# A change to a kernel

A Trainium2 kernel in raw Bass. Each change is traced through the code before it is run; then its result is given, and at the end why.

## The inputs

From the reference program:

~~~python
kernel_name = 'mk_cond_seq_d4_seqx_r8_fd9f0c'
~~~

The reference program's inputs, by name, type and shape:

~~~text
x: float32 [32, 32, 128]
condB_theta: float32 [32]
condB_phi: float32 [32]
itok_B_34_63: int32 [32]
fside_Bx16xSxS_0: float32 [32, 16, 32, 32]
itok_B_0_15: int32 [32]
condB_gatescore: float32 [32]
mask_Bx1xSxS_bk0: bool [32, 1, 32, 32]
L1_cond_W_ada: float32 [128, 256]
L1_cond_b_ada: float32 [256]
L1_cond_Wq: float32 [128, 128]
L1_cond_bq: float32 [128]
L1_cond_Wk: float32 [128, 128]
L1_cond_bk: float32 [128]
L1_cond_Wv: float32 [128, 128]
L1_cond_bv: float32 [128]
L1_cond_Wo: float32 [128, 128]
L1_cond_bo: float32 [128]
L1_cond_W1: float32 [128, 512]
L1_cond_b1: float32 [512]
L1_cond_W2: float32 [512, 128]
L1_cond_b2: float32 [128]
L1_cond_g2: float32 [128]
L1_cond_beta2: float32 [128]
L2_cond_down_W: float32 [32, 128]
L2_cond_down_b: float32 [32]
L2_cond_up_W: float32 [128, 32]
L2_cond_up_b: float32 [128]
L2_cond_expert_W: float32 [16, 32, 32]
L2_cond_expert_b: float32 [16, 32]
L2_cond_domain_emb: float32 [16, 32]
L2_cond_ln_gamma: float32 [128]
L2_cond_ln_beta: float32 [128]
L3_cond_Wq: float32 [128, 128]
L3_cond_bq: float32 [128]
L3_cond_Wk: float32 [128, 128]
L3_cond_bk: float32 [128]
L3_cond_Wv: float32 [128, 128]
L3_cond_bv: float32 [128]
L3_cond_Wo: float32 [128, 128]
L3_cond_bo: float32 [128]
L3_cond_W1: float32 [128, 512]
L3_cond_b1: float32 [512]
L3_cond_W2: float32 [512, 128]
L3_cond_b2: float32 [128]
L3_cond_gamma1: float32 [128]
L3_cond_beta1: float32 [128]
L3_cond_gamma2: float32 [128]
L3_cond_beta2: float32 [128]
~~~

## The kernel

This version passes the check below. Parts that the changes do not touch are left out, as marked.

~~~python
from contextlib import ExitStack
import numpy as np
import concourse.bass as bass
from concourse import mybir
F32 = mybir.dt.float32
BF16 = mybir.dt.bfloat16
I32 = mybir.dt.int32
U8 = mybir.dt.uint8
ALU = mybir.AluOpType
ACT = mybir.ActivationFunctionType
AX = mybir.AxisListType
B, S, D, F, H = 32, 32, 128, 512, 16
DH = D // H
P = 128
CHUNKS = 4
HB = B // CHUNKS
TOK = HB * S
TILES = TOK // P
TB = P // S
G = D // 32
J = 32 // DH
FC = F // P
A, E = 32, 16
EPS = 1e-5
MASKED = -1e30
MAGIC = 12582912.0
TWO_PI_HI = 6.28125
TWO_PI_LO = 2 * np.pi - TWO_PI_HI
PI_BELOW = 3.1415925
NSTAT = 6
LAYER_STEPS = ["transposes_in", "features_in", "project_qk", "residual_in", "spread_k", "spread_q", "scores",
# ... lines 32 to 35 left out
ADAPTER_STEPS = ["adapter_transposes", "adapter_residual", "adapter_features", "adapter_down",
                 "adapter_gelu", "adapter_expert", "adapter_bias", "adapter_up", "adapter_out",
                 "adapter_rstd", "adapter_norm", "rstd_in3", "norm_in3"]
STEPS = [(name, 1) for name in ["rotate", "rstd_in1", "modulate", "mask_bias"] + LAYER_STEPS] \
    + [(name, 2) for name in ADAPTER_STEPS] + [(name, 3) for name in LAYER_STEPS]
TURNS = "00000101010101201201201201230123012301230123012301230123012301230123012301230123012301230123012301230123012301230123012301230123012301230123012301230123012301230123012301230123012301230123012301230123012301230123012301230123012301230123012301230123012301230123123123123123232323233333"
COLS = {}
# ... lines 43 to 47 left out
NCOLS = sum(w for _, w in COLS.values())
ROWS = ["ada_scale", "ada_shift", "bo1", "b21", "up_b", "ln_g", "ln_b", "bo3", "b23"]
CONSTS = {}
# ... lines 51 to 55 left out
NCONSTS = sum(w for _, w in CONSTS.values())
# ... lines 57 to 59 left out
    def put(name, value):
        at, width = CONSTS[name]
        c[:, at:at + width] = value
# ... lines 63 to 76 left out
def cond_seq(nc, x, fside, mask, cols, rows, consts, w_ada, w1, w3, experts, up_wT, scalars, steps,
             domains, out):
    with ExitStack() as ctx:
        def sb(name, shape, dt=F32):
            return ctx.enter_context(nc.sbuf_tensor(name, shape, dt))
        def sem(name):
            return ctx.enter_context(nc.semaphore(name))
        cols_sb = sb("cols_sb", [P, NCOLS])
        rows_sb = sb("rows_sb", [P, len(ROWS), D])
# ... lines 86 to 88 left out
        expert_sb = sb("expert_sb", [E + 1, A * A + 2 * A])
# ... lines 90 to 94 left out
        def col(name):
            at, width = COLS[name]
            return cols_sb[:, at:at + width]
        def row(name):
            return rows_sb[:, ROWS.index(name), :]
        def const(name, rows_=P):
            at, width = CONSTS[name]
            return const_sb[0:rows_, at:at + width]
        ident = const("ident")
        wq, wk, wv, wo, wf1, wf2 = ({} for _ in range(6))
        for layer in (1, 3):
# ... lines 106 to 116 left out
        ada_seq = sb("ada_seq", [P, 2 * D])
        of_token = sb("of_token", [P, B, S])
        hot = sb("hot", [E + 1, 6, B])
        wselT = sb("wselT", [A, B, A])
        ebias = sb("ebias", [A, B])
# ... lines 122 to 127 left out
        def each(name, shape, dt=F32):
            return [sb(f"{name}_{c}", shape, dt) for c in range(CHUNKS)]
# ... lines 130 to 154 left out
        ps = [ctx.enter_context(nc.psum_tensor(f"ps_{c}", [P, 4 * TOK], F32)) for c in range(CHUNKS)]
        def slot(c, i, width=TOK):
            return ps[c][:, i * TOK:i * TOK + width]
        def slot_tiles(c, i):
            return slot(c, i).rearrange("p (t n) -> p t n", t=TILES)
        (consts_in, cols_in, rows_in, wada_in, small_in, steps_in, up_in, expert_in, mask_in, out_done) = (
            sem(n) for n in ("consts_in", "cols_in", "rows_in", "wada_in", "small_in", "steps_in", "up_in",
                             "expert_in", "mask_in", "out_done"))
        w_in = {1: sem("w1_in"), 3: sem("w3_in")}
        x_in = [sem("x_in_0"), sem("x_in_rest")]
        bias_in = [sem(f"bias_in_{c}") for c in range(CHUNKS)]
        (pool_setup, angles_set, sin_set, rot_spread, rot_set, emb_angle, emb_silu, emb_set,
         dve_steps, hot_set, sel_made, sel_set, bo_made, bo_set, small_set, ada_made, seq_made) = (
            sem(n) for n in ("pool_setup", "angles_set", "sin_set", "rot_spread", "rot_set", "emb_angle",
                             "emb_silu", "emb_set", "dve_steps", "hot_set", "sel_made",
                             "sel_set", "bo_made", "bo_set", "small_set", "ada_made", "seq_made"))
        def per_chunk(name):
            return [sem(f"{name}_{c}") for c in range(CHUNKS)]
        (bias_masked, modulated, transposed, feat_ready, stats_done, scale_made, normed, projected,
         k_spread, q_spread, v_spread, scored, softmax_steps, subtracted, exped, prob_T, ctx_made, recip_made, ctx_ready,
         tokens_made, mid_ready, res_b_ready, mid_b_ready, ffn1_made, ffn_act, post_ready,
         adapter_made, down_act, adapter_steps, gated) = (
            per_chunk(n) for n in ("bias_masked", "modulated", "transposed", "feat_ready", "stats_done",
                                   "scale_made", "normed", "projected", "k_spread", "q_spread", "v_spread", "scored",
                                   "softmax_steps", "subtracted", "exped", "prob_T", "ctx_made", "recip_made",
                                   "ctx_ready", "tokens_made", "mid_ready", "res_b_ready", "mid_b_ready",
                                   "ffn1_made", "ffn_act", "post_ready", "adapter_made", "down_act",
                                   "adapter_steps", "gated"))
        def upto(layer, count, each_layer):
            return (layer // 2) * each_layer + count
        TRANSPOSE = {"in1": 1, "mid1": 2, "adapter": 3, "in3": 4, "mid3": 5}
        PRODUCT = {"attn1": 1, "ffn1": 2, "up": 3, "attn3": 4, "ffn3": 5}
        NORM = {"in1": 0, "mid1": 1, "adapter": 2, "in3": 3, "mid3": 4}
        NORMED = {"mid1": 1, "in3": 2, "mid3": 3}
        MIDDLE = {"mid1": 1, "adapter": 2, "mid3": 3}
        STAT_STEPS = 2 * TILES + 1
        def rows_of(tensor, c, b0=0, b1=HB):
            return tensor[c][:, b0:b1].rearrange("p b g s -> p (b g) s")
        def score_rows(c, b0=0, b1=HB):
            return ps[c][:, b0 * P:b1 * P].rearrange("p (n s) -> p n s", s=S)
        def peaks(c, b0=0, b1=HB):
            return peak[c][:, b0:b1, :].rearrange("p b g -> p (b g)").unsqueeze(2)\
                .to_broadcast([P, (b1 - b0) * G, S])
        LAST = CHUNKS - 1
        experts_ps, ebias_ps = ps[LAST][0:A, 0:A * B], slot(2, 2, B)
        seq_ps = slot(2, 0)
        rot_ps, bo1_ps, bo3_ps = slot(1, 2, B // TB * 9), slot(0, 2, D), slot(0, 1, D)
        SOFTMAX_STEPS = {1: 3, 3: 2}
        SUB = HB // 2
        def run_steps(parts):
            done = [0] * CHUNKS
            for c in map(int, TURNS):
                name, layer = STEPS[done[c]]
                done[c] += 1
                if name in parts:
                    parts[name](layer, c)
        block = ctx.enter_context(nc.Block())
        @block.sync
        def _(sp):
            sp.dma_start(scalar_sb[:, :, :], scalars).then_inc(small_in, 16)
            sp.dma_start(const_sb[:, :], consts).then_inc(consts_in, 16)
            sp.dma_start(steps_sb[:, :], steps.partition_broadcast(P)).then_inc(steps_in, 16)
            sp.dma_start(xin[0][:, :, :], x[:, 0:TILES, :]).then_inc(x_in[0], 16)
            sp.dma_start(wada_sb[:, :], w_ada).then_inc(wada_in, 16)
            sp.dma_start(rows_sb[:, :, :], rows.partition_broadcast(P)).then_inc(rows_in, 16)
            sp.dma_start(cols_sb[:, :], cols).then_inc(cols_in, 16)
            sp.dma_start(w_sb[1][:, :], w1).then_inc(w_in[1], 16)
            for c in range(1, CHUNKS):
                sp.dma_start(xin[c][:, :, :], x[:, c * TILES:(c + 1) * TILES, :]).then_inc(x_in[1], 16)
            for c in range(CHUNKS):
                b0, b1 = c * HB, (c + 1) * HB
                sp.dma_start(bias[:, b0:b1], fside[:, b0:b1]).then_inc(bias_in[c], 16)
            sp.dma_start(w_sb[3][:, :], w3).then_inc(w_in[3], 16)
            for c in range(CHUNKS):
                sp.wait_ge(gated[c], TILES)
                dst = out.rearrange("(u b) s d -> (b s) u d", b=TB)[:, c * TILES:(c + 1) * TILES, :]
                sp.dma_start(dst, post[c][:, :, :]).then_inc(out_done, 16)
            sp.wait_ge(out_done, 16 * CHUNKS)
        @block.gpsimd
        def _(pool):
            pool.memset(half_pow[:, :], -0.5).then_inc(pool_setup, 1)
            pool.memset(emb[:, B:P], 0.0).then_inc(pool_setup, 1)
            pool.wait_ge(consts_in, 16)
            pool.tensor_copy(of_token[:, :, :], ident[:, 0:B].unsqueeze(2).to_broadcast([P, B, S])).then_inc(pool_setup, 1)
            for c in range(CHUNKS):
                pool.memset(vs[c][:, :, :, :], 0.0).then_inc(pool_setup, 1)
            def norm_scale(which, c):
                pool.wait_ge(stats_done[c], (NORM[which] + 1) * STAT_STEPS)
                pool.tensor_tensor(rstd[c][:, :], rstd[c][:, :], half_pow[:, :], ALU.pow).then_inc(scale_made[c], 1)
            def mask_bias(c):
                b0, b1 = c * HB, (c + 1) * HB
                pool.wait_ge(mask_in, 16 * J)
                pool.tensor_scalar(mask_f[:, b0:b1, :], mask_u8[:, b0:b1, :], MASKED, None,
                                   ALU.mult).then_inc(bias_masked[c], 1)
                pool.wait_ge(bias_masked[c], 1)
                pool.wait_ge(bias_in[c], 16)
                for b in range(b0, b1, 4):
                    pool.tensor_tensor(bias[:, b:b + 4], bias[:, b:b + 4],
                                       mask_f[:, b:b + 4, :].unsqueeze(2).to_broadcast([P, 4, G, S]),
                                       ALU.add).then_inc(bias_masked[c], 1)
            def add_row(dst, src, what):
                return pool.tensor_tensor(dst, src, what.unsqueeze(1).to_broadcast([P, TILES, D]), ALU.add)
            def residual_in(layer, c):
                pool.wait_ge(bo_set, layer // 2 + 1)
                if layer == 1:
                    pool.wait_ge(modulated[c], 4 + 2 * TILES)
                else:
                    pool.wait_ge(adapter_steps[c], 1 + 2 * TILES)
                add_row(res_b[c][:, :, :], res[c][:, :, :], bo_all[:, layer // 2, :]).then_inc(res_b_ready[c], 1)
            def residual_mid(layer, c):
                pool.wait_ge(mid_ready[c], MIDDLE[f"mid{layer}"])
                pool.wait_ge(rows_in, 16)
                add_row(mid_b[c][:, :, :], mid[c][:, :, :], row(f"b2{layer}")).then_inc(mid_b_ready[c], 1)
                if layer == 3:
                    t0 = c * TILES
                    gate = rot[:, t0:t0 + TILES, 8:9].to_broadcast([P, TILES, D])
                    for n, (what, op) in enumerate([(res[c][:, :, :], ALU.subtract), (gate, ALU.mult),
                                                    (res[c][:, :, :], ALU.add)]):
                        pool.wait_ge(mid_b_ready[c], upto(3, n + 1, 1))
                        pool.tensor_tensor(mid_b[c][:, :, :], mid_b[c][:, :, :], what,
                                           op).then_inc(mid_b_ready[c], 1)
            def subtract(layer, c):
                if layer == 1:
                    pool.wait_ge(softmax_steps[c], SOFTMAX_STEPS[1] - 1)
                    pool.tensor_tensor(rows_of(sc, c, SUB), rows_of(sc, c, SUB), peaks(c, SUB),
                                       ALU.subtract).then_inc(subtracted[c], 1)
            def residual_adapter(c):
                pool.wait_ge(post_ready[c], 1)
                add_row(post_b[c][:, :, :], post[c][:, :, :], row("up_b")).then_inc(post_ready[c], 1)
            run_steps({
                "rstd_in1": lambda layer, c: norm_scale("in1", c), "mask_bias": lambda layer, c: mask_bias(c),
# ... lines 286 to 291 left out
        def _(sca):
            sca.dma_start(domain_sb[:, :], domains.partition_broadcast(E + 1)).then_inc(expert_in, 16)
            sca.dma_start(expert_sb[0:E, :], experts).then_inc(expert_in, 16)
            at = CONSTS["ident"][0]
            sca.dma_start(expert_sb[E:E + 1, 0:A * A].rearrange("p (o a) -> p o a", o=A),
# ... lines 297 to 299 left out
            sca.activation(rot4[:, :, 0:8], angle[:, :, :], ACT.Sin).then_inc(sin_set, 1)
            sca.wait_ge(emb_angle, 1)
            sca.activation(emb_t[:, :], emb_e[:, :], ACT.Sin).then_inc(sin_set, 1)
            sca.wait_ge(sin_set, 2)
            sca.activation(emb[:, 0:B], emb_t[:, :], ACT.Silu).then_inc(emb_silu, 1)
            for j in range(J):
                sca.dma_start(mask_u8[j * S:(j + 1) * S, :, :], mask).then_inc(mask_in, 16)
            sca.dma_start(up_sb[:, :], up_wT).then_inc(up_in, 16)
            sca.preload_act_table_set("natural_log_exp_and_others")
            sca.wait_ge(sel_made, 1)
            sca.copy(wselT[:, :, :].rearrange("a b o -> a o b"),
                     experts_ps.rearrange("a (o b) -> a o b", b=B)).then_inc(sel_set, 1)
            sca.copy(ebias[:, :], ebias_ps[0:A, :]).then_inc(sel_set, 1)
            def features(which, c, at_slot, affine=None):
                sca.wait_ge(transposed[c], TRANSPOSE[which])
                sca.wait_ge(cols_in, 16)
                if affine:
                    ins = sca.activation(feat[c][:, :], slot(c, at_slot), ACT.Identity, scale=col(affine[0]),
                                         bias=col(affine[1]))
                else:
                    ins = sca.activation(feat[c][:, :], slot(c, at_slot), ACT.Copy)
                ins.then_inc(feat_ready[c], 1)
            def features_in(layer, c):
                features(f"in{layer}", c, 3, ("gin3", "bin3") if layer == 3 else None)
            def features_mid(layer, c):
                features(f"mid{layer}", c, 0, (f"g{layer}", f"beta{layer}"))
            def spread_q(layer, c):
                sca.wait_ge(small_set, 2)
                sca.wait_ge(projected[c], upto(layer, 2, 3))
                for j in range(J):
                    sca.activation(qs[c][:, :, j, :], slot(c, 0).rearrange("p (b s) -> p b s", b=HB),
                                   ACT.Identity, scale=const("qspread")[:, j:j + 1],
                                   bias=qbias[:, layer // 2, j:j + 1]).then_inc(q_spread[c], 1)
            def spread_v(layer, c):
                sca.wait_ge(projected[c], upto(layer, 3, 3))
                sca.wait_ge(pool_setup, c + 4)
                for j in range(J):
                    src = slot(c, 1)[j * 32:(j + 1) * 32, :].rearrange("p (n d) -> p n d", d=DH)
                    dst = vs[c][j * 32:(j + 1) * 32].rearrange("p b g f -> p (b g) f")
                    sca.copy(dst[:, :, j * DH:(j + 1) * DH], src).then_inc(v_spread[c], 1)
            def exps(layer, c):
                sca.wait_ge(softmax_steps[c], upto(layer, SOFTMAX_STEPS[layer], SOFTMAX_STEPS[1]))
                if layer == 1:
                    sca.wait_ge(subtracted[c], 1)
                sca.activation(rows_of(sc, c), rows_of(sc, c), ACT.Exp).then_inc(exped[c], 1)
            def recip(layer, c):
                sca.wait_ge(ctx_made[c], upto(layer, 1, 2))
                sca.activation(rsum[c][:, :], slot(c, 2), ACT.Ln).then_inc(recip_made[c], 1)
                sca.wait_ge(recip_made[c], upto(layer, 1, 2))
                sca.activation(rsum[c][:, :], rsum[c][:, :], ACT.Exp, scale=-1.0).then_inc(recip_made[c], 1)
            def gelu(layer, c):
                func = ACT.Gelu_apprx_sigmoid if layer == 1 else ACT.Gelu
                for i in range(FC):
                    sca.wait_ge(ffn1_made[c], upto(layer, 2 * (i // 2) + 2, FC))
                    sca.activation(act[c][:, i, :], slot(c, i), func,
                                   bias=col(f"b1{layer}")[:, i:i + 1]).then_inc(ffn_act[c], 1)
            def adapter_gelu(c):
                sca.wait_ge(adapter_made[c], 1)
                sca.activation(hid[c], slot(c, 0)[0:A, :], ACT.Gelu,
                               bias=col("down_b")[0:A, :]).then_inc(down_act[c], 1)
            run_steps({
                "features_in": features_in, "spread_q": spread_q, "spread_v": spread_v, "exps": exps, "recip": recip,
                "features_mid": features_mid, "gelu": gelu,
                "adapter_features": lambda layer, c: features("adapter", c, 3),
                "adapter_gelu": lambda layer, c: adapter_gelu(c)})
        @block.tensor
        def _(pe):
            def transpose_tiles(which, src, c, at_slot):
                for t in range(TILES):
                    last = pe.transpose(slot(c, at_slot)[:, t * P:(t + 1) * P], src[c][:, t, :], ident)
                last.then_inc(transposed[c], 1)
            pe.wait_ge(consts_in, 16)
            pe.wait_ge(sin_set, 1)
            pe.matmul(rot_ps, const("to_tokens", TB),
                      rot4[:, :, :].rearrange("p t c -> p (t c)"), start=True, stop=True).then_inc(rot_spread, 1)
            def choose_experts():
                pe.wait_ge(expert_in, 48)
                pe.wait_ge(hot_set, 1)
                for o in range(A):
                    pe.matmul(experts_ps[:, o * B:(o + 1) * B], expert_sb[:, o * A:(o + 1) * A],
                              hot[:, 5, :], start=True, stop=True)
                pe.matmul(ebias_ps[0:A, :], expert_sb[0:E, A * A:A * A + A], hot[0:E, 5, :], start=True,
                          stop=False)
                pe.matmul(ebias_ps[0:A, :], expert_sb[0:E, A * A + A:A * A + 2 * A], hot[0:E, 1, :],
                          start=False, stop=True).then_inc(sel_made, 1)
            pe.wait_ge(wada_in, 16)
            pe.wait_ge(emb_silu, 1)
            pe.wait_ge(pool_setup, 3)
            pe.matmul(seq_ps, emb[:, :], wada_sb[:, :], start=True, stop=True).then_inc(seq_made, 1)
            pe.wait_ge(emb_set, 1)
            for c in range(CHUNKS):
                if c == LAST:
                    choose_experts()
                    pe.wait_ge(sel_set, 2)
                for t in range(TILES):
                    b0 = c * HB + t * TB
                    last = pe.matmul(ps[c][:, t * 2 * D:(t + 1) * 2 * D],
                                     of_token[:, b0:b0 + TB, :].rearrange("p b s -> p (b s)"),
                                     ada_seq[:, :], start=True, stop=True)
                last.then_inc(ada_made, 1)
            def bv_out(layer, where):
                pe.wait_ge(w_in[layer], 16)
                pe.matmul(where, col(f"bv{layer}").to_broadcast([P, P]), wo[layer], start=True,
                          stop=True).then_inc(bo_made, 1)
            pe.wait_ge(cols_in, 16)
            bv_out(1, bo1_ps)
            def transposes_in(layer, c):
                if layer == 1:
                    pe.wait_ge(modulated[c], 4 + 2 * TILES)
                    pe.wait_ge(rot_set, 1)
                    pe.wait_ge(bo_set, 1)
                else:
                    pe.wait_ge(normed[c], NORMED["in3"] * TILES)
                transpose_tiles(f"in{layer}", res if layer == 1 else norm, c, 3)
            def project_qk(layer, c):
                pe.wait_ge(feat_ready[c], TRANSPOSE[f"in{layer}"])
                for i, w in ((2, wk[layer]), (0, wq[layer])):
                    pe.matmul(slot(c, i), w, feat[c][:, :], start=True, stop=True).then_inc(projected[c], 1)
            def project_v(layer, c):
                pe.wait_ge(softmax_steps[c], 1 if layer == 1 else upto(3, SOFTMAX_STEPS[3], SOFTMAX_STEPS[1]))
                for b in range(HB):
                    for j in range(J):
                        last = pe.matmul(slot(c, 1)[j * 32:(j + 1) * 32, b * 32:(b + 1) * 32],
                                         feat[c][:, b * S:(b + 1) * S],
                                         wv[layer].rearrange("p (g f) -> p g f", g=G)[:, :, j * DH:(j + 1) * DH],
                                         start=True, stop=True)
                last.then_inc(projected[c], 1)
            def scores(layer, c):
                pe.wait_ge(small_set, 3)
                pe.wait_ge(k_spread[c], upto(layer, 1, 1))
                pe.wait_ge(q_spread[c], upto(layer, J, J))
                for b in range(HB):
                    if layer == 3 and b % 4 == 0:
                        pe.matmul(ps[c][:, b * P:(b + 4) * P], ident_b[:, :],
                                  causal_b[:, :].unsqueeze(1).to_broadcast([P, 4 * G, S]), start=True, stop=False)
                    last = pe.matmul(ps[c][:, b * P:(b + 1) * P], qs[c][:, b].rearrange("p j s -> p (j s)"),
                                     ks[c][:, :, b, :], start=(layer == 1),
                                     stop=(layer == 1 or b % 4 == 3))
                last.then_inc(scored[c], 1)
            def context(layer, c):
                pe.wait_ge(prob_T[c], upto(layer, 1, 1))
                pe.wait_ge(v_spread[c], upto(layer, J, J))
                for g in range(G):
                    last = pe.matmul(slot(c, 2)[32 * g:32 * g + 32, :], const("ones_diag"), pt[c][:, :, g, :],
                                     start=True, stop=True)
                last.then_inc(ctx_made[c], 1)
                for b in range(HB):
                    for g in range(G):
                        last = pe.matmul(slot(c, 0)[32 * g:32 * g + 32, b * S:(b + 1) * S],
                                         vs[c][:, b, g, :], pt[c][:, b, g, :], start=True, stop=True)
                last.then_inc(ctx_made[c], 1)
            def attn_out(layer, c):
                pe.wait_ge(ctx_ready[c], upto(layer, 1, 1))
                for t in range(TILES):
                    last = pe.matmul(slot(c, 3)[:, t * D:(t + 1) * D], ctxT[c][:, t * P:(t + 1) * P], wo[layer],
                                     start=True, stop=True)
                last.then_inc(tokens_made[c], 1)
            def transposes_mid(layer, c):
                pe.wait_ge(normed[c], NORMED[f"mid{layer}"] * TILES)
                transpose_tiles(f"mid{layer}", norm, c, 0)
            def ffn_in(layer, c):
                pe.wait_ge(feat_ready[c], TRANSPOSE[f"mid{layer}"])
                for i in range(FC):
                    pe.matmul(slot(c, i), wf1[layer][:, i * P:(i + 1) * P], feat[c][:, :], start=True,
                              stop=True).then_inc(ffn1_made[c], 1)
            def ffn_out(layer, c):
                pe.wait_ge(ffn_act[c], upto(layer, FC, FC))
                for t in range(TILES):
                    for i in range(FC):
                        last = pe.matmul(slot(c, 0)[:, t * D:(t + 1) * D], act[c][:, i, t * P:(t + 1) * P],
                                         wf2[layer][:, i, :], start=(i == 0), stop=(i == FC - 1))
                last.then_inc(tokens_made[c], 1)
            def adapter_transposes(c):
                pe.wait_ge(post_ready[c], 1)
                transpose_tiles("adapter", post, c, 3)
                if c == 0:
                    bv_out(3, bo3_ps)
            def adapter_down(c):
                pe.wait_ge(feat_ready[c], TRANSPOSE["adapter"])
                pe.matmul(slot(c, 0)[0:A, :], col("down_wT"), feat[c][:, :], start=True, stop=True)\
                    .then_inc(adapter_made[c], 1)
            def adapter_expert(c):
                pe.wait_ge(down_act[c], 1)
                for b in range(HB):
                    last = pe.matmul(slot(c, 2)[0:A, b * S:(b + 1) * S], wselT[:, c * HB + b, :],
                                     hid[c][:, b * S:(b + 1) * S], start=True, stop=True)
                last.then_inc(adapter_made[c], 1)
            def adapter_up(c):
                pe.wait_ge(adapter_steps[c], 1)
                pe.wait_ge(up_in, 16)
                for t in range(TILES):
                    last = pe.matmul(slot(c, 0)[:, t * D:(t + 1) * D], hid2[c][:, t * P:(t + 1) * P], up_sb[:, :],
                                     start=True, stop=True)
                last.then_inc(tokens_made[c], 1)
            run_steps({
                "transposes_in": transposes_in, "project_qk": project_qk, "project_v": project_v, "scores": scores, "context": context,
                "attn_out": attn_out, "transposes_mid": transposes_mid, "ffn_in": ffn_in, "ffn_out": ffn_out,
                "adapter_transposes": lambda layer, c: adapter_transposes(c),
                "adapter_down": lambda layer, c: adapter_down(c),
                "adapter_expert": lambda layer, c: adapter_expert(c),
                "adapter_up": lambda layer, c: adapter_up(c)})
        @block.vector
        def _(dve):
            linked = [0]
            def link(ins):
                linked[0] += 1
                ins.then_inc(dve_steps, 1)
                dve.wait_ge(dve_steps, linked[0])
            def reduce_angle(a, t, turns, phase):
                link(dve.tensor_scalar(t, a, 1 / (2 * np.pi), turns, ALU.mult, ALU.add))
                link(dve.tensor_scalar(t, t, MAGIC, None, ALU.add))
                link(dve.tensor_scalar(t, t, -MAGIC, None, ALU.add))
                link(dve.scalar_tensor_tensor(a, t, -TWO_PI_HI, a, ALU.mult, ALU.add))
                link(dve.scalar_tensor_tensor(a, t, -float(TWO_PI_LO), a, ALU.mult, ALU.add))
                link(dve.tensor_scalar(a, a, phase, PI_BELOW, ALU.add, ALU.min))
                return dve.tensor_scalar(a, a, -PI_BELOW, None, ALU.max)
# ... lines 516 to 525 left out
            dve.wait_ge(consts_in, 16)
            dve.wait_ge(steps_in, 16)
            link(dve.tensor_copy(emb_t[:, :], steps_sb[:, :]))
            link(dve.tensor_scalar(emb_e[:, :], emb_t[:, :], 40.0, const("freq"), ALU.mult, ALU.mult))
            reduce_angle(emb_e[:, :], emb_t[:, :], const("turns"), const("phase")).then_inc(emb_angle, 1)
            dve.wait_ge(rows_in, 16)
            link(dve.tensor_scalar(row("ada_scale"), row("ada_scale"), 1.0, None, ALU.add))
            dve.wait_ge(rot_spread, 1)
            dve.tensor_copy(rot[:, :, :].rearrange("p t c -> p (t c)"), rot_ps).then_inc(rot_set, 1)
            dve.wait_ge(seq_made, 1)
            dve.tensor_tensor(ada_seq[:, :], seq_ps, rows_sb[:, 0:2, :].rearrange("p r n -> p (r n)"),
                              ALU.add).then_inc(emb_set, 1)
            def one_hot_domains():
                dve.wait_ge(expert_in, 48)
                link(dve.tensor_copy(hot[:, 0, :], domain_sb[:, :]))
                link(dve.tensor_scalar(hot[:, 2, :], hot[:, 0, :], 0.0, float(E - 1), ALU.max, ALU.min))
                dve.tensor_tensor(hot[:, 3, :], hot[:, 0, :], hot[:, 2, :], ALU.is_equal)
                link(dve.tensor_scalar(hot[:, 1, :], hot[:, 2, :], const("expert_no", E + 1), None, ALU.is_equal))
                link(dve.scalar_tensor_tensor(hot[:, 4, :], hot[:, 1, :], const("row_e", E + 1), hot[:, 3, :],
                                              ALU.subtract, ALU.mult))
                dve.tensor_scalar(hot[:, 5, :], hot[:, 4, :], const("row_e", E + 1), None,
                                  ALU.add).then_inc(hot_set, 1)
            def small_operands():
                dve.wait_ge(cols_in, 16)
                for layer in (1, 3):
                    dve.tensor_scalar(qbias[:, layer // 2, :], const("qspread"), col(f"bq{layer}"), None,
                                      ALU.mult).then_inc(small_set, 1)
                dve.tensor_copy(causal_b[:, :], const("causal"))
                dve.tensor_copy(ident_b[:, :], ident).then_inc(small_set, 1)
            def norm_stats(which, c, src):
                n = NORM[which] * STAT_STEPS
                for t in range(TILES):
                    dve.bn_stats(stats[c][:, t, :], src[c][:, t, :]).then_inc(stats_done[c], 1)
                for t in range(TILES):
                    dve.wait_ge(stats_done[c], n + TILES)
                    dve.bn_aggr(mv[c][:, t, :], stats[c][:, t, :]).then_inc(stats_done[c], 1)
                dve.wait_ge(stats_done[c], n + 2 * TILES)
                dve.tensor_scalar(rstd[c][:, :], mv[c][:, :, 1], EPS, None, ALU.add).then_inc(stats_done[c], 1)
            def norm_apply(which, c, src):
                dve.wait_ge(scale_made[c], NORM[which] + 1)
                for t in range(TILES):
                    dve.tensor_scalar(norm[c][:, t, :], src[c][:, t, :], mv[c][:, t, 0:1], rstd[c][:, t:t + 1],
                                      ALU.subtract, ALU.mult).then_inc(normed[c], 1)
            def rotate(c):
                dve.wait_ge(x_in[min(c, 1)], 16 if c == 0 else 16 * (CHUNKS - 1))
                dve.wait_ge(rot_set, 1)
                t0 = c * TILES
                x4 = xin[c][:, :, :].rearrange("p t (i f) -> p t i f", f=4)
# ... lines 574 to 576 left out
                for i in range(2):
                    dve.tensor_tensor(sin_part[:, :, :, :, i], x5[:, :, :, :, 1 - i],
                                      s4[:, :, :, i].unsqueeze(2).to_broadcast([P, TILES, D // 4, 2]),
                                      ALU.mult).then_inc(modulated[c], 1)
                dve.tensor_tensor(xrot[c][:, :, :].rearrange("p t (i f) -> p t i f", f=4), x4,
                                  rot[:, t0:t0 + TILES, 0:4].unsqueeze(2).to_broadcast([P, TILES, D // 4, 4]),
                                  ALU.mult).then_inc(modulated[c], 1)
                dve.wait_ge(modulated[c], 3)
                dve.tensor_tensor(xrot[c][:, :, :], xrot[c][:, :, :], norm[c][:, :, :], ALU.add).then_inc(modulated[c], 1)
                dve.wait_ge(modulated[c], 4)
                norm_stats("in1", c, xrot)
                if c == 0:
                    one_hot_domains()
                    small_operands()
            def modulate(c):
                dve.wait_ge(ada_made, c + 1)
                dve.wait_ge(scale_made[c], NORM["in1"] + 1)
                ada = ps[c][:, 0:2 * TOK].rearrange("p (t r n) -> p t r n", t=TILES, r=2)
                for t in range(TILES):
                    dve.scalar_tensor_tensor(norm[c][:, t, :], xrot[c][:, t, :], mv[c][:, t, 0:1],
                                             ada[:, t, 0, :], ALU.subtract, ALU.mult).then_inc(modulated[c], 1)
                for t in range(TILES):
                    dve.wait_ge(modulated[c], 4 + TILES)
                    dve.scalar_tensor_tensor(res[c][:, t, :], norm[c][:, t, :], rstd[c][:, t:t + 1],
                                             ada[:, t, 1, :], ALU.mult, ALU.add).then_inc(modulated[c], 1)
                if c == 0:
                    dve.wait_ge(bo_made, 1)
                    dve.tensor_tensor(bo_all[:, 0, :], bo1_ps, row("bo1"), ALU.add).then_inc(bo_set, 1)
            def spread(layer, c):
                dve.wait_ge(projected[c], upto(layer, 1, 3))
                dve.scalar_tensor_tensor(ks[c][:, :, :, :].rearrange("p g b s -> p g (b s)"),
                                         slot(c, 2).unsqueeze(1).to_broadcast([P, G, TOK]), col(f"bk{layer}"),
                                         const("kspread").unsqueeze(2).to_broadcast([P, G, TOK]), ALU.add,
                                         ALU.mult).then_inc(k_spread[c], 1)
            def softmax(layer, c):
# ... lines 612 to 614 left out
                if layer == 1:
                    dve.wait_ge(bias_masked[c], 1 + HB // 4)
                    dve.tensor_tensor(rows_of(sc, c), src,
                                      bias[:, c * HB:(c + 1) * HB].rearrange("p b g s -> p (b g) s"),
                                      ALU.add).then_inc(softmax_steps[c], 1)
                    dve.wait_ge(softmax_steps[c], before + 1)
                    before, src = before + 1, rows_of(sc, c)
# ... lines 622 to 629 left out
            def transpose_probs(layer, c):
                dve.wait_ge(exped[c], upto(layer, 1, 1))
                dve.transpose(pt[c][:, :, :, :].rearrange("p b g s -> p (b g s)"),
                              sc[c][:, :, :, :].rearrange("p b g s -> p (b g s)")).then_inc(prob_T[c], 1)
            def context(layer, c):
                dve.wait_ge(ctx_made[c], upto(layer, 2, 2))
                dve.wait_ge(recip_made[c], upto(layer, 2, 2))
                dve.tensor_tensor(ctxT[c][:, :], slot(c, 0), rsum[c][:, :], ALU.mult).then_inc(ctx_ready[c], 1)
            def middle(layer, c):
                dve.wait_ge(tokens_made[c], PRODUCT[f"attn{layer}"])
                dve.wait_ge(res_b_ready[c], upto(layer, 1, 1))
                dve.tensor_tensor(mid[c][:, :, :], slot_tiles(c, 3), res_b[c][:, :, :], ALU.add).then_inc(mid_ready[c], 1)
                dve.wait_ge(mid_ready[c], MIDDLE[f"mid{layer}"])
                norm_stats(f"mid{layer}", c, mid)
            def norm_mid(layer, c):
                norm_apply(f"mid{layer}", c, mid)
            def after_ffn(layer, c):
                dve.wait_ge(tokens_made[c], PRODUCT[f"ffn{layer}"])
                if layer == 1:
                    dve.wait_ge(mid_b_ready[c], 1)
                    dve.tensor_tensor(post[c][:, :, :], slot_tiles(c, 0), mid_b[c][:, :, :],
                                      ALU.add).then_inc(post_ready[c], 1)
                else:
                    dve.wait_ge(mid_b_ready[c], upto(3, 4, 1))
                    for t in range(TILES):
                        dve.scalar_tensor_tensor(post[c][:, t, :], slot_tiles(c, 0)[:, t, :],
                                                 rot[:, c * TILES + t, 8:9], mid_b[c][:, t, :], ALU.mult,
                                                 ALU.add).then_inc(gated[c], 1)
            def adapter_bias(c):
                dve.wait_ge(adapter_made[c], 2)
                if c == 0:
                    dve.wait_ge(bo_made, 2)
                    dve.tensor_tensor(bo_all[:, 1, :], bo3_ps, row("bo3"), ALU.add).then_inc(bo_set, 1)
                dve.tensor_tensor(hid2[c].rearrange("a (b s) -> a b s", b=HB),
                                  slot(c, 2)[0:A, :].rearrange("a (b s) -> a b s", b=HB),
                                  ebias[:, c * HB:(c + 1) * HB].unsqueeze(2).to_broadcast([A, HB, S]),
                                  ALU.add).then_inc(adapter_steps[c], 1)
            def adapter_out(c):
                dve.wait_ge(tokens_made[c], PRODUCT["up"])
                dve.wait_ge(post_ready[c], 2)
                dve.tensor_tensor(mid[c][:, :, :], slot_tiles(c, 0), post_b[c][:, :, :], ALU.add).then_inc(mid_ready[c], 1)
                dve.wait_ge(mid_ready[c], MIDDLE["adapter"])
                norm_stats("adapter", c, mid)
            def adapter_norm(c):
                dve.wait_ge(scale_made[c], NORM["adapter"] + 1)
                for t in range(TILES):
                    dve.scalar_tensor_tensor(norm[c][:, t, :], mid[c][:, t, :], mv[c][:, t, 0:1], row("ln_g"),
                                             ALU.subtract, ALU.mult).then_inc(adapter_steps[c], 1)
                for t in range(TILES):
                    dve.wait_ge(adapter_steps[c], 1 + TILES)
                    dve.scalar_tensor_tensor(res[c][:, t, :], norm[c][:, t, :], rstd[c][:, t:t + 1],
                                             row("ln_b"), ALU.mult, ALU.add).then_inc(adapter_steps[c], 1)
                dve.wait_ge(adapter_steps[c], 1 + 2 * TILES)
                norm_stats("in3", c, res)
            def norm_in3(c):
                norm_apply("in3", c, res)
# ... lines 686 to 691 left out
def kernel(**inputs):
# ... lines 693 to 695 left out
    def layer(prefix):
        parts = [a[prefix + n] for n in ("Wq", "Wk", "Wv", "Wo", "W1")]
        w2 = a[prefix + "W2"].reshape(FC, P, D).transpose(1, 0, 2).reshape(P, FC * D)
        return np.concatenate(parts + [w2], axis=1)
    def column(name):
        v = a[name].reshape(-1, P if a[name].size >= P else a[name].size)
        return np.pad(v, ((0, 0), (0, P - v.shape[1]))).T
# ... lines 703 to 728 left out
    args = [nc.dram_tensor(f"in_{name}", v.shape, mybir.dt.from_np(v.dtype), kind="ExternalInput").ap()
            for name, v in arrays.items()]
    out = nc.dram_tensor("out", (B, S, D), F32, kind="ExternalOutput").ap()
# ... lines 732 to 735 left out
~~~

## The check

Each version is built for the chip and then run in the instruction-level simulator with its race detector on. The run must end, and the outputs must be finite and agree with the reference within bounds. A version can fail by a data race, a semaphore race, a deadlock, NaN or inf, wrong values, a read of memory that it has not written, or a refusal by the build. The simulator fills memory that was never written with NaN and refuses most reads of bytes that still belong to an earlier tile.

## Change 1, to the kernel above

~~~diff
--- before.py
+++ after.py
@@ -164,22 +164,22 @@
         x_in = [sem("x_in_0"), sem("x_in_rest")]
         bias_in = [sem(f"bias_in_{c}") for c in range(CHUNKS)]
         (pool_setup, angles_set, sin_set, rot_spread, rot_set, emb_angle, emb_silu, emb_set,
-         dve_steps, hot_set, sel_made, sel_set, bo_made, bo_set, small_set, ada_made, seq_made) = (
+         dve_steps, hot_set, sel_made, sel_set, bo_made, bo_set, small_set, seq_made) = (
             sem(n) for n in ("pool_setup", "angles_set", "sin_set", "rot_spread", "rot_set", "emb_angle",
                              "emb_silu", "emb_set", "dve_steps", "hot_set", "sel_made",
-                             "sel_set", "bo_made", "bo_set", "small_set", "ada_made", "seq_made"))
+                             "sel_set", "bo_made", "bo_set", "small_set", "seq_made"))
         def per_chunk(name):
             return [sem(f"{name}_{c}") for c in range(CHUNKS)]
-        (bias_masked, modulated, transposed, feat_ready, stats_done, scale_made, normed, projected,
+        (bias_masked, ada_made, modulated, transposed, feat_ready, stats_done, scale_made, normed, projected,
          k_spread, q_spread, v_spread, scored, softmax_steps, subtracted, exped, prob_T, ctx_made, recip_made, ctx_ready,
          tokens_made, mid_ready, res_b_ready, mid_b_ready, ffn1_made, ffn_act, post_ready,
-         adapter_made, down_act, adapter_steps, gated) = (
-            per_chunk(n) for n in ("bias_masked", "modulated", "transposed", "feat_ready", "stats_done",
+         adapter_made, down_act, adapter_steps) = (
+            per_chunk(n) for n in ("bias_masked", "ada_made", "modulated", "transposed", "feat_ready", "stats_done",
                                    "scale_made", "normed", "projected", "k_spread", "q_spread", "v_spread", "scored",
                                    "softmax_steps", "subtracted", "exped", "prob_T", "ctx_made", "recip_made",
                                    "ctx_ready", "tokens_made", "mid_ready", "res_b_ready", "mid_b_ready",
                                    "ffn1_made", "ffn_act", "post_ready", "adapter_made", "down_act",
-                                   "adapter_steps", "gated"))
+                                   "adapter_steps"))
         def upto(layer, count, each_layer):
             return (layer // 2) * each_layer + count
         TRANSPOSE = {"in1": 1, "mid1": 2, "adapter": 3, "in3": 4, "mid3": 5}
@@ -198,7 +198,7 @@
         LAST = CHUNKS - 1
         experts_ps, ebias_ps = ps[LAST][0:A, 0:A * B], slot(2, 2, B)
         seq_ps = slot(2, 0)
-        rot_ps, bo1_ps, bo3_ps = slot(1, 2, B // TB * 9), slot(0, 2, D), slot(0, 1, D)
+        rot_ps, bo1_ps, bo3_ps = slot(1, 2, B // TB * 9), slot(1, 3, D), slot(0, 1, D)
         SOFTMAX_STEPS = {1: 3, 3: 2}
         SUB = HB // 2
         def run_steps(parts):
@@ -226,7 +226,7 @@
                 sp.dma_start(bias[:, b0:b1], fside[:, b0:b1]).then_inc(bias_in[c], 16)
             sp.dma_start(w_sb[3][:, :], w3).then_inc(w_in[3], 16)
             for c in range(CHUNKS):
-                sp.wait_ge(gated[c], TILES)
+                sp.wait_ge(post_ready[c], 2 + TILES)
                 dst = out.rearrange("(u b) s d -> (b s) u d", b=TB)[:, c * TILES:(c + 1) * TILES, :]
                 sp.dma_start(dst, post[c][:, :, :]).then_inc(out_done, 16)
             sp.wait_ge(out_done, 16 * CHUNKS)
@@ -306,10 +306,11 @@
                 sca.dma_start(mask_u8[j * S:(j + 1) * S, :, :], mask).then_inc(mask_in, 16)
             sca.dma_start(up_sb[:, :], up_wT).then_inc(up_in, 16)
             sca.preload_act_table_set("natural_log_exp_and_others")
-            sca.wait_ge(sel_made, 1)
-            sca.copy(wselT[:, :, :].rearrange("a b o -> a o b"),
-                     experts_ps.rearrange("a (o b) -> a o b", b=B)).then_inc(sel_set, 1)
-            sca.copy(ebias[:, :], ebias_ps[0:A, :]).then_inc(sel_set, 1)
+            def take_experts():
+                sca.wait_ge(sel_made, 1)
+                sca.copy(wselT[:, :, :].rearrange("a b o -> a o b"),
+                         experts_ps.rearrange("a (o b) -> a o b", b=B)).then_inc(sel_set, 1)
+                sca.copy(ebias[:, :], ebias_ps[0:A, :]).then_inc(sel_set, 1)
             def features(which, c, at_slot, affine=None):
                 sca.wait_ge(transposed[c], TRANSPOSE[which])
                 sca.wait_ge(cols_in, 16)
@@ -358,6 +359,7 @@
                 sca.activation(hid[c], slot(c, 0)[0:A, :], ACT.Gelu,
                                bias=col("down_b")[0:A, :]).then_inc(down_act[c], 1)
             run_steps({
+                "rotate": lambda layer, c: take_experts() if c == LAST else None,
                 "features_in": features_in, "spread_q": spread_q, "spread_v": spread_v, "exps": exps, "recip": recip,
                 "features_mid": features_mid, "gelu": gelu,
                 "adapter_features": lambda layer, c: features("adapter", c, 3),
@@ -386,28 +388,30 @@
             pe.wait_ge(emb_silu, 1)
             pe.wait_ge(pool_setup, 3)
             pe.matmul(seq_ps, emb[:, :], wada_sb[:, :], start=True, stop=True).then_inc(seq_made, 1)
-            pe.wait_ge(emb_set, 1)
-            for c in range(CHUNKS):
-                if c == LAST:
-                    choose_experts()
-                    pe.wait_ge(sel_set, 2)
-                for t in range(TILES):
-                    b0 = c * HB + t * TB
-                    last = pe.matmul(ps[c][:, t * 2 * D:(t + 1) * 2 * D],
-                                     of_token[:, b0:b0 + TB, :].rearrange("p b s -> p (b s)"),
-                                     ada_seq[:, :], start=True, stop=True)
-                last.then_inc(ada_made, 1)
             def bv_out(layer, where):
                 pe.wait_ge(w_in[layer], 16)
                 pe.matmul(where, col(f"bv{layer}").to_broadcast([P, P]), wo[layer], start=True,
                           stop=True).then_inc(bo_made, 1)
             pe.wait_ge(cols_in, 16)
+            pe.wait_ge(rot_set, 1)
             bv_out(1, bo1_ps)
+            def ada(c):
+                pe.wait_ge(emb_set, 1)
+                if c == LAST:
+                    pe.wait_ge(sel_set, 2)
+                for t in range(TILES):
+                    b0 = c * HB + t * TB
+                    last = pe.matmul(ps[c][:, t * 2 * D:(t + 1) * 2 * D],
+                                     of_token[:, b0:b0 + TB, :].rearrange("p b s -> p (b s)"),
+                                     ada_seq[:, :], start=True, stop=True)
+                last.then_inc(ada_made[c], 1)
             def transposes_in(layer, c):
                 if layer == 1:
                     pe.wait_ge(modulated[c], 4 + 2 * TILES)
-                    pe.wait_ge(rot_set, 1)
-                    pe.wait_ge(bo_set, 1)
+                    if c == 1:
+                        pe.wait_ge(bo_set, 1)
+                    elif c == 2:
+                        pe.wait_ge(sel_set, 2)
                 else:
                     pe.wait_ge(normed[c], NORMED["in3"] * TILES)
                 transpose_tiles(f"in{layer}", res if layer == 1 else norm, c, 3)
@@ -492,7 +496,8 @@
                                      start=True, stop=True)
                 last.then_inc(tokens_made[c], 1)
             run_steps({
-                "transposes_in": transposes_in, "project_qk": project_qk, "project_v": project_v, "scores": scores, "context": context,
+                "rotate": lambda layer, c: choose_experts() if c == LAST else None,
+                "rstd_in1": lambda layer, c: ada(c), "transposes_in": transposes_in, "project_qk": project_qk, "project_v": project_v, "scores": scores, "context": context,
                 "attn_out": attn_out, "transposes_mid": transposes_mid, "ffn_in": ffn_in, "ffn_out": ffn_out,
                 "adapter_transposes": lambda layer, c: adapter_transposes(c),
                 "adapter_down": lambda layer, c: adapter_down(c),
@@ -532,9 +537,6 @@
             link(dve.tensor_scalar(row("ada_scale"), row("ada_scale"), 1.0, None, ALU.add))
             dve.wait_ge(rot_spread, 1)
             dve.tensor_copy(rot[:, :, :].rearrange("p t c -> p (t c)"), rot_ps).then_inc(rot_set, 1)
-            dve.wait_ge(seq_made, 1)
-            dve.tensor_tensor(ada_seq[:, :], seq_ps, rows_sb[:, 0:2, :].rearrange("p r n -> p (r n)"),
-                              ALU.add).then_inc(emb_set, 1)
             def one_hot_domains():
                 dve.wait_ge(expert_in, 48)
                 link(dve.tensor_copy(hot[:, 0, :], domain_sb[:, :]))
@@ -583,13 +585,18 @@
                                   ALU.mult).then_inc(modulated[c], 1)
                 dve.wait_ge(modulated[c], 3)
                 dve.tensor_tensor(xrot[c][:, :, :], xrot[c][:, :, :], norm[c][:, :, :], ALU.add).then_inc(modulated[c], 1)
+                if c == 0:
+                    dve.wait_ge(seq_made, 1)
+                    dve.tensor_tensor(ada_seq[:, :], seq_ps, rows_sb[:, 0:2, :].rearrange("p r n -> p (r n)"),
+                                      ALU.add).then_inc(emb_set, 1)
                 dve.wait_ge(modulated[c], 4)
                 norm_stats("in1", c, xrot)
                 if c == 0:
+                    small_operands()
+                elif c == 1:
                     one_hot_domains()
-                    small_operands()
             def modulate(c):
-                dve.wait_ge(ada_made, c + 1)
+                dve.wait_ge(ada_made[c], 1)
                 dve.wait_ge(scale_made[c], NORM["in1"] + 1)
                 ada = ps[c][:, 0:2 * TOK].rearrange("p (t r n) -> p t r n", t=TILES, r=2)
                 for t in range(TILES):
@@ -654,7 +661,7 @@
                     for t in range(TILES):
                         dve.scalar_tensor_tensor(post[c][:, t, :], slot_tiles(c, 0)[:, t, :],
                                                  rot[:, c * TILES + t, 8:9], mid_b[c][:, t, :], ALU.mult,
-                                                 ALU.add).then_inc(gated[c], 1)
+                                                 ALU.add).then_inc(post_ready[c], 1)
             def adapter_bias(c):
                 dve.wait_ge(adapter_made[c], 2)
                 if c == 0:
~~~

### Trace

1. Hunks in order.
 - Semaphores: `ada_made` becomes one per chunk; `gated` is dropped.
 - `bo1_ps` moves from `slot(0, 2, D)` to `slot(1, 3, D)`.
 - The SP output wait becomes `post_ready[c], 2 + TILES`.
 - Scalar: the two copies out of `experts_ps` and `ebias_ps` become `take_experts()`, called at step "rotate" for chunk LAST = 3.
 - PE setup: the `ada` loop with `choose_experts()` leaves the preamble; `pe.wait_ge(rot_set, 1)` is put before `bv_out(1, bo1_ps)`; `ada(c)` is defined.
 - PE `transposes_in`: the waits become `bo_set` for c == 1 and `sel_set, 2` for c == 2.
 - PE `run_steps`: "rotate" runs `choose_experts()` for chunk 3 and "rstd_in1" runs `ada(c)`.
 - DVE: the `ada_seq` add moves into `rotate(0)`; `small_operands` runs in rotate(0) and `one_hot_domains` in rotate(1); `modulate` waits on `ada_made[c]`; `after_ffn` layer 3 increments `post_ready`.

2. Sizes. HB = 8, TOK = 256, TILES = 2. A slot is 256 fp32 = 1 KiB, so slots 0 and 1 share one 2 KiB bank of `ps[c]` and slots 2 and 3 the other. `ada(c)` fills 2 × 256 columns, which are slots 0 and 1. `ebias_ps` and `seq_ps` lie in ps[2], in different banks; `experts_ps` is 512 columns of ps[3].

3. `ada_made`. Each `ada(c)` ends with `last.then_inc(ada_made[c], 1)`, and `modulate(c)` waits for 1 on that same semaphore. One increment, one wait, for c = 0, 1, 2, 3. The count agrees.

4. `bo1_ps` beside `rot_ps`. Both are in the second bank of ps[1]. DVE reads `rot_ps` and increments `rot_set`; PE waits `rot_set, 1` before `bv_out(1, ...)`. DVE then reads `bo1_ps` in modulate(0) after `bo_made, 1` and increments `bo_set`. The next PE write into that bank is transposes_in(1,1) to slot 3, which waits `bo_set, 1`. `ada(1)` goes to the other bank. The PSUM page of the Trainium skill sets collisions by bank and quadrant, and the pairs in that bank are ordered.

5. Does the moved `ada_seq` add stall DVE? rotate(0) waits `seq_made, 1`. The PE matmul for it needs `wada_in`, `emb_silu` and `pool_setup` 3, all fed before DVE's rotate: `emb_angle` is incremented earlier in DVE program order, and Pool's three setup increments come before its `run_steps`. `rot_spread` needs only `sin_set` and `consts_in`. `row("ada_scale")` is finished through `link`. `ada(c)` waits `emb_set`, so `ada_seq` is written before it is read, and `seq_ps` has been read before `ada(2)` overwrites ps[2] slots 0 and 1.

6. `post_ready`. Layer 1 adds 1 and `residual_adapter` adds 1, giving 2. Layer 3 adds TILES = 2, giving 4 = 2 + TILES. The output DMA waits for 4. `adapter_out` has waited for 2 before DVE makes the later increments, so no different increment can satisfy that wait. The order is sound.

7. `small_operands` in rotate(0) feeds `qbias`, `causal_b` and `ident_b` before the waits on `small_set`. `one_hot_domains` in rotate(1) fills `hot` before `hot_set`. Its wait `expert_in, 48` depends on the Scalar queue's DMAs; the last of the issuing lines is left out (lines 297 to 299). Neither mover waits on a later DVE instruction.

8. Where do `choose_experts` and the new waits fall on the PE queue? `run_steps` consumes TURNS, whose start is `0000010101010120120120120123`: five 0s, then 1 0 1 0 1 0 1 0 1, then 2 0 1 2 0 1 2 0 1 2 0 1 2, then the first 3. Each chunk takes `STEPS[done[c]]`. The first five steps are rotate, rstd_in1, modulate, mask_bias, transposes_in, the last being the first name of `LAYER_STEPS`.

9. First trips on PE. Chunk 0: `ada(0)`, transposes_in(0). Then chunk 1 rotate (None), chunk 1 rstd_in1 = `ada(1)`, project_qk(0), transposes_in(1) at chunk 1's fifth turn. Then chunk 2 rotate (None), `ada(2)`, scores(0), project_qk(1), and so on.

10. Middle trip. Chunk 2 has turns at 15, 18, 21, 24 and 27, counting characters from 1. The fifth, character 27, is `transposes_in(1, 2)`. The first character 3 is character 28: chunk 3's "rotate", which on PE is `choose_experts()`. So transposes_in(1,2) is emitted immediately ahead of `choose_experts()` on the PE queue, as character 27 is followed by character 28 with nothing between.

11. Does anything satisfy the wait there? transposes_in(1,2) executes `pe.wait_ge(sel_set, 2)`. The two increments of `sel_set` are the Scalar copies in `take_experts`, which first does `sca.wait_ge(sel_made, 1)`. `sel_made` is incremented only by the last matmul of `choose_experts()`: `start=False, stop=True).then_inc(sel_made, 1)`. That matmul is behind the wait in PE's own instruction stream.

12. Can PE pass the wait? A wait holds the PE sequencer, and the tensor page allows only LDWEIGHTS to be pulled ahead, with MATMULs starting in program order. The matmul behind the wait cannot run. The cycle is PE wait → `sel_set` → Scalar copy → `sel_made` → PE matmul behind that wait.

13. Could PE be saved by `sel_set` from elsewhere? Its printed increments are only those two copies; before the change `choose_experts()` stood in the PE preamble ahead of all turns. The later `ada(3)` wait, at chunk 3's second turn, follows `choose_experts()` and would be fine; only the c == 2 wait is placed too early.

14. Does PE reach that wait? transposes_in(0) needs modulated[0] = 8, made by DVE after `ada_made[0]`, Pool's `scale_made[0]` and `modulated` 4 + TILES. transposes_in(1) needs `bo_set`, from modulate(0). scores(0) needs `small_set` 3, k_spread and q_spread, all from turns before 27. If an earlier one stalled, the result would be a stall as well.

15. Forecast weighing. Steps 3 to 7 leave no race or wrong count. The cycle of steps 10 to 12 holds on every schedule, because it is one engine waiting on its own later instruction. The last chunks never complete, no output DMA for them is issued, and SP waits for ever. The expected first failure is a deadlock, with the PE stuck at `sel_set` in transposes_in of chunk 2.

Verdict before the run: it deadlocks (chance of passing: 3 in 100).

### Result

The version deadlocked.

~~~text
DeadlockException: Deadlock detected!
simulate(): machine quiescent with 12 timeline(s) still parked — deadlock:
  Core 0: PE waits for ACT, ACT waits for PE.
  Core 0: PE is stuck at I-588 (Matmult, kernel.py:371): sel_set (Sem129) is 0 and must be >= 2. ACT I-270 (TensorCopy, kernel.py:311) would add 1, but ACT is stuck at it; 1 more instruction would add to it.
  Core 0: ACT is stuck at I-270 (TensorCopy, kernel.py:311): sel_made (Sem128) is 0 and must be >= 1. PE I-625 (Matmult, kernel.py:385) would add 1, but comes 36 instructions after I-588, where PE is stuck.
  Core 0: SP is stuck at I-69 (DMACopy, kernel.py:231): post_ready_0 (Sem238) is 0 and must be >= 4. PL I-152 (TensorTensor, kernel.py:256) would add 1, but comes 12 instructions after I-131, where PL is stuck; 3 more instructions would add to it.
  Core 0: DVE is stuck at I-1721 (EventSemaphore, just before kernel.py:603): ada_made_3 (Sem141) is 0 and must be >= 1. PE I-662 (Matmult, kernel.py:404) would add 1, but comes 71 instructions after I-588, where PE is s
~~~

## Trying a fix

Steps 10 to 12 found it: PE I-588 needs `sel_set` 2, ACT I-270 needs `sel_made`, incremented by PE I-625, 36 instructions behind. Both movers must precede `transposes_in(1, 2)`. Chunk 2's "rotate" does, while its wait stays, since `ebias_ps` shares slot 3's bank.

~~~diff
--- before.py
+++ after.py
@@ -360,5 +360,5 @@
                                bias=col("down_b")[0:A, :]).then_inc(down_act[c], 1)
             run_steps({
-                "rotate": lambda layer, c: take_experts() if c == LAST else None,
+                "rotate": lambda layer, c: take_experts() if c == 2 else None,
                 "features_in": features_in, "spread_q": spread_q, "spread_v": spread_v, "exps": exps, "recip": recip,
                 "features_mid": features_mid, "gelu": gelu,
@@ -497,5 +497,5 @@
                 last.then_inc(tokens_made[c], 1)
             run_steps({
-                "rotate": lambda layer, c: choose_experts() if c == LAST else None,
+                "rotate": lambda layer, c: choose_experts() if c == 2 else None,
                 "rstd_in1": lambda layer, c: ada(c), "transposes_in": transposes_in, "project_qk": project_qk, "project_v": project_v, "scores": scores, "context": context,
                 "attn_out": attn_out, "transposes_mid": transposes_mid, "ffn_in": ffn_in, "ffn_out": ffn_out,
~~~

At turn 15 PE emits the expert matmuls, and Scalar its copies, before the wait of turn 27. `hot_set` comes from DVE's turn 6, so it needs nothing later. `experts_ps` takes A * B = 1024 columns, all of ps[3], whose next writer `ada(3)` still waits for `sel_set`. The risk is a stall or race at another moved line that the deadlock hid; the printed orderings make that unlikely. Chance of passing: 88 in 100.

The patched version passed the check.

The run confirms that with `choose_experts()` and `take_experts()` at chunk 2's "rotate" the deadlock is gone and no race appears; the patched version was not run on a chip. The patch cures the fault. It gives up part of the change: PE and ACT take the experts at turn 15, not 28. That `hot_set` arrives also rests on `expert_in` reaching 48, and part of the code that issues the last of those DMAs is left out. "Both movers must precede" is too strict: the message shows ACT already at I-270, its copy at turn 28, while PE was held at turn 27. Only `choose_experts()` had to move ahead of the wait in PE's queue to break this cycle; a run with that move alone is not shown.

## Why change 1 failed

One engine's queue must hold a producer ahead of each of that engine's own waits on what it yields, also where the yield comes back through another engine. The rule comes from the code and from the Trainium skill's TensorE page: matmuls start in program order and only LDWEIGHTS is pulled ahead. Before the change `choose_experts()` stood in PE's preamble, ahead of every turn. A chip would hang too; not run.

The trace in hindsight. The forecast was right. Steps 8 to 12 decided it, by the real cause. Step 2 is false in one figure: `experts_ps` is A * B = 32 × 32 = 1024 columns, the whole of ps[3] and so both of its banks, not 512. The verdict did not rest on it. The message settles step 14's doubt: PE did reach the wait. It also shows SP held at `post_ready_0`, so even chunk 0's output is never sent. Step 7 touched left-out lines for `expert_in`, but the verdict did not rest on them. Steps 3 to 7 found no other fault in the rest; the patched version keeps those parts, except that the expert steps run one chunk earlier, and it passed.

To carry over. When a producer is moved from an engine's preamble into an interleaved schedule, recount the schedule and check that each wait on what it yields, through other engines too, stands after it in that engine's own queue.
